# A change to a kernel

A Trainium2 kernel in raw Bass. Each change is traced through the code before it is run; then its result is given, and at the end why.

## The inputs

From the reference program:

~~~python
kernel_name = 'mk_dlrm_tower_d1_rec_r8_d7e81d'
~~~

The reference program's inputs, by name, type and shape:

~~~text
dense_ctx: float32 [512, 16]
ids: int32 [512, 32]
tbl_0: float32 [1000, 256]
tbl_1: float32 [1000, 256]
tbl_2: float32 [1250, 256]
tbl_3: float32 [12500, 256]
tbl_4: float32 [1000, 256]
tbl_5: float32 [1000, 256]
tbl_6: float32 [1000, 256]
tbl_7: float32 [1000, 256]
tbl_8: float32 [1250, 256]
tbl_9: float32 [1250, 256]
tbl_10: float32 [12500, 256]
tbl_11: float32 [1250, 256]
tbl_12: float32 [1000, 256]
tbl_13: float32 [1000, 256]
tbl_14: float32 [12500, 256]
tbl_15: float32 [12500, 256]
tbl_16: float32 [1000, 256]
tbl_17: float32 [12500, 256]
tbl_18: float32 [12500, 256]
tbl_19: float32 [1000, 256]
tbl_20: float32 [1250, 256]
tbl_21: float32 [12500, 256]
tbl_22: float32 [1250, 256]
tbl_23: float32 [12500, 256]
tbl_24: float32 [1250, 256]
tbl_25: float32 [1000, 256]
tbl_26: float32 [1000, 256]
tbl_27: float32 [1250, 256]
tbl_28: float32 [1250, 256]
tbl_29: float32 [1000, 256]
tbl_30: float32 [1250, 256]
tbl_31: float32 [1250, 256]
W_top1: float32 [512, 512]
b_top1: float32 [512]
W_top2: float32 [512, 256]
b_top2: float32 [256]
W_top3: float32 [256, 1]
~~~

## The kernel

This version passes the check below.

~~~python
from contextlib import ExitStack
import concourse.bass as bass
from concourse import mybir
F32 = mybir.dt.float32
F32R = mybir.dt.float32r
I32 = mybir.dt.int32
ALU = mybir.AluOpType
ACT = mybir.ActivationFunctionType
P = 128
QUAD = 32
def table_bases(rows):
    bases, at = [], 0
    for r in rows:
        bases.append(at)
        at += r
    return bases
def dlrm_tower(nc, ids, row_base, tables, dense_t, identity, w1_pairs, w1_dense, b1, w2, b2, w3, out):
    BATCH, F = ids.shape
    D = tables.shape[1]
    H1 = w1_pairs.shape[2]
    H2 = w2.shape[1]
    ND = dense_t.shape[0]
    SPT = P // F
    TILES = BATCH // SPT
    TPU, TPQ, TPC = 2, 4, P // SPT
    UPC, QPC = TPC // TPU, TPC // TPQ
    CHUNKS = TILES // TPC
    KD = D // P
    JJ = F // (P // QUAD)
    N1, N2 = H1 // P, H2 // P
    SPLIT_TILES = 4 * TPQ
    LAG = TPU + 1
    IDX_GROUP = TPQ
    EARLY_QUADS = 6
    L1_STEP, L2_STEP, L3_STEP = 6, 23, 27
    L1_PACE = 5
    L1_MATMULS = N1 * (JJ + 1)
    MOVE_UNIT = 2 * EARLY_QUADS + 1
    H1_UNIT, H2_UNIT, Y_UNIT = L2_STEP // TPU - 1, L3_STEP // TPU - 1, L3_STEP // TPU
    FILLERS = 16
    BLOCKS, ACT_BLOCKS = 16, 6
    MOVES = 3
    assert D == 2 * P and F == QUAD and H1 == 4 * P and TILES == P and L1_STEP + 2 * L1_MATMULS // L1_PACE < L2_STEP
    with ExitStack() as ctx:
        def sb(name, shape, dt=F32):
            return ctx.enter_context(nc.sbuf_tensor(name, shape, dt))
        def psum(name, shape):
            return ctx.enter_context(nc.psum_tensor(name, shape, F32))
        def sem(name):
            return ctx.enter_context(nc.semaphore(name))
        ids_sb = sb("ids_sb", [TILES, P], I32)
        ids_first = sb("ids_first", [P, IDX_GROUP], I32)
        ids_f = sb("ids_f", [TILES, P])
        base_sb = sb("base_sb", [P, 1])
        idx = sb("idx", [P, TILES + TPC], I32)
        idx_now = sb("idx_now", [P, TPC], I32)
        ident = sb("ident", [P, P])
        rows = sb("rows", [P, TPC, D])
        hi_lo = sb("hi_lo", [P, SPLIT_TILES * KD, 2, P], F32R)
        hi_hi = sb("hi_hi", [P, 2, TPQ, P])
        sums = sb("sums", [P, TPC, P])
        pairs = sb("pairs", [P, JJ, P])
        w1_sb = sb("w1_sb", [P, JJ, H1])
        w1d_sb = sb("w1d_sb", [ND, H1])
        dense_sb = sb("dense_sb", [ND, BATCH])
        b1_sb = sb("b1_sb", [P, N1])
        w2_sb = sb("w2_sb", [P, N1, H2])
        b2_sb = sb("b2_sb", [P, N2])
        w3_sb = sb("w3_sb", [P, N2])
        h1 = sb("h1", [P, N1, P])
        h2 = sb("h2", [P, N2, P])
        y = sb("y", [1, BATCH])
        turned = psum("turned", [P, 2, TPU * KD, P])
        gram = psum("gram", [P, 2, TPQ, 2, P])
        p1 = psum("p1", [P, N1, P])
        p2 = psum("p2", [P, 4, P])
        ids_in = sem("ids_in")
        ids_first_in = sem("ids_first_in")
        base_in = sem("base_in")
        ident_in = sem("ident_in")
        weights_in = sem("weights_in")
        ids_float = sem("ids_float")
        ids_turned = sem("ids_turned")
        idx_made = sem("idx_made")
        idx_ready = sem("idx_ready")
        row_in = [sem(f"row_in{s}") for s in range(TPC)]
        units_turned = sem("units_turned")
        units_rounded = sem("units_rounded")
        units_split = sem("units_split")
        quads_multiplied = sem("quads_multiplied")
        quads_copied = sem("quads_copied")
        quads_summed = sem("quads_summed")
        moved_act = sem("moved_act")
        moved_dve = sem("moved_dve")
        p1_done = sem("p1_done")
        h1_ready = sem("h1_ready")
        p2_done = sem("p2_done")
        h2_ready = sem("h2_ready")
        p3_done = sem("p3_done")
        y_ready = sem("y_ready")
        out_done = sem("out_done")
        SPLIT_START, SUM_START, MUL_START = 2, 2, SPLIT_TILES // TPQ
        WEIGHT_DMAS = 7
        block = ctx.enter_context(nc.Block())
        def move_pairs(copy, part, blocks):
            t0, t1 = ((0, EARLY_QUADS * TPQ), (EARLY_QUADS * TPQ, TPC))[part // 2]
            half = len(blocks) // 2
            blocks = (blocks[:half], blocks[half:], blocks)[part]
            for m in blocks:
                g, q = m // (P // QUAD), m % (P // QUAD)
                src = sums[QUAD * g:QUAD * (g + 1), t0:t1, QUAD * g + JJ * q:QUAD * g + JJ * (q + 1)]
                dst = pairs[QUAD * q:QUAD * (q + 1), :, SPT * t0 + g:SPT * t1:SPT].rearrange("p j t -> p t j")
                last = copy(dst, src)
            return last
        def split_part(u, which):
            at = (u * TPU % SPLIT_TILES) * KD
            return hi_lo[:, at:at + TPU * KD, which, :]
        def last_p1(n):
            return gram[:, n // 2, n % 2 * TPU, 0, :]
        def last_p2(n):
            return (p1, p2)[n][:, 0, :]
        last_p3 = turned[0:1, 0, 0, :]
        @block.sync
        def _(sp):
            with nc.allow_non_contiguous_dma(reason="4 tiles' ids, so that the first gathers can start"):
                sp.dma_start(ids_first[:, :], ids[0:IDX_GROUP * SPT, :].rearrange("(t b) f -> (b f) t", b=SPT)
                             ).then_inc(ids_first_in, 16)
            sp.dma_start(ids_sb[:, :], ids.rearrange("(t b) f -> t (b f)", b=SPT)).then_inc(ids_in, 16)
            sp.dma_start(w1_sb[:, :, :], w1_pairs).then_inc(weights_in, 16)
            sp.dma_start(w2_sb[:, :, :], w2.rearrange("(k p) n -> p k n", p=P)).then_inc(weights_in, 16)
            sp.wait_ge(y_ready, 1 + CHUNKS)
            sp.dma_start(out, y[:, :]).then_inc(out_done, 16)
            sp.wait_ge(out_done, 16)
        @block.gpsimd
        def _(pool):
            with pool.Fori(0, CHUNKS) as c:
                for s in range(TPC):
                    if s % IDX_GROUP == 0:
                        pool.wait_ge(idx_ready, c * (TPC // IDX_GROUP) + s // IDX_GROUP + 1)
                        nc.gpsimd.nop(nofuse=True)
                    pool.indirect_dma_start(rows[:, s, :], None, tables,
                                            bass.IndirectOffsetOnAxis(idx_now[:, s:s + 1], 0)).then_inc(row_in[s], 16)
        @block.tensor
        def _(pe):
            def turn(c, t):
                unit = c * UPC + t // TPU
                if t % TPU == 0:
                    pe.wait_ge(units_split, unit + 1)
                pe.wait_ge(row_in[t], c * 16 + 16)
                for kd in range(KD):
                    last = nc.tensor.transpose(turned[:, t // TPU % 2, t % TPU * KD + kd, :],
                                               rows[:, t, kd * P:(kd + 1) * P], ident[:, :])
                if t % TPU == TPU - 1:
                    last.then_inc(units_turned, 1)
            def multiply(c, t):
                if t % TPU == 0:
                    pe.wait_ge(units_split, c * UPC + (SPLIT_START + t // TPU + 1))
                if t % TPQ == 0:
                    pe.wait_ge(quads_summed, c * QPC + t // TPQ + 1)
                for kd in range(KD):
                    at = (t % SPLIT_TILES) * KD + kd
                    last = nc.tensor.matmul(gram[:, t // TPQ % 2, t % TPQ, :, :].rearrange("p a b -> p (a b)"),
                                            hi_lo[:, at, 0, :], hi_lo[:, at, :, :].rearrange("p a b -> p (a b)"),
                                            start=(kd == 0), stop=(kd == KD - 1))
                if t % TPQ == TPQ - 1:
                    last.then_inc(quads_multiplied, 1)
            def first_layer(c, m0, m1):
                for m in range(m0, min(m1, L1_MATMULS)):
                    if m == 0:
                        pe.wait_ge(weights_in, 16 * WEIGHT_DMAS)
                        pe.wait_ge(moved_act, c * MOVES + MOVES)
                        pe.wait_ge(moved_dve, c * MOVES + MOVES)
                    n, k = m // (JJ + 1), m % (JJ + 1)
                    cols = slice(n * P, (n + 1) * P)
                    if k == 0:
                        nc.tensor.matmul(p1[:, n, :], w1d_sb[:, cols], dense_sb[:, bass.ds(c * P, P)],
                                         start=True, stop=False)
                        continue
                    last = nc.tensor.matmul(p1[:, n, :], w1_sb[:, k - 1, cols], pairs[:, k - 1, :],
                                            start=False, stop=(k == JJ))
                    if m == L1_MATMULS - 1:
                        last.then_inc(p1_done, 1)
            def second_layer(c, n):
                if n == 0:
                    pe.wait_ge(h1_ready, c + 1)
                    pe.wait_ge(y_ready, c + 1)
                for k in range(N1):
                    last = nc.tensor.matmul(p2[:, n, :], w2_sb[:, k, n * P:(n + 1) * P], h1[:, k, :],
                                            start=(k == 0), stop=(k == N1 - 1))
                if n == N2 - 1:
                    last.then_inc(p2_done, 1)
            def third_layer(c):
                pe.wait_ge(h2_ready, c + 1)
                for k in range(N2):
                    last = nc.tensor.matmul(p2[0:1, 2, :], w3_sb[:, k:k + 1], h2[:, k, :],
                                            start=(k == 0), stop=(k == N2 - 1))
                last.then_inc(p3_done, 1)
            def chunk(c, first):
                for t in range(TPC):
                    turn(c, t)
                    if t >= LAG:
                        multiply(c, t - LAG)
                    elif not first:
                        multiply(c - 1, t - LAG + TPC)
                    if not first and t >= L1_STEP:
                        first_layer(c - 1, (t - L1_STEP) * L1_PACE // 2, (t - L1_STEP + 1) * L1_PACE // 2)
                    if not first and L2_STEP <= t < L2_STEP + N2:
                        second_layer(c - 1, t - L2_STEP)
                    if not first and t == L3_STEP:
                        third_layer(c - 1)
            nc.tensor.sem_inc(quads_multiplied, MUL_START)
            nc.tensor.sem_inc(p1_done, 1)
            pe.wait_ge(ident_in, 16)
            pe.wait_ge(ids_float, 1)
            nc.tensor.transpose(p2[:, 3, :], ids_f[:, :], ident[:, :]).then_inc(ids_turned, 1)
            chunk(0, True)
            with pe.Fori(1, CHUNKS) as c:
                chunk(c, False)
            c = CHUNKS - 1
            for t in range(TPC - LAG, TPC):
                multiply(c, t)
            for _ in range(FILLERS):
                nc.tensor.matmul(turned[:, 0, 0:2, :].rearrange("p a b -> p (a b)"), hi_lo[:, 0, 0, :],
                                 hi_lo[:, 0, :, :].rearrange("p a b -> p (a b)"), start=True, stop=True)
            pe.wait_ge(moved_act, c * MOVES + MOVES)
            pe.wait_ge(moved_dve, c * MOVES + MOVES)
            for n in range(N1):
                cols = slice(n * P, (n + 1) * P)
                nc.tensor.matmul(last_p1(n), w1d_sb[:, cols], dense_sb[:, c * P:(c + 1) * P], start=True, stop=False)
                for k in range(JJ):
                    last = nc.tensor.matmul(last_p1(n), w1_sb[:, k, cols], pairs[:, k, :],
                                            start=False, stop=(k == JJ - 1))
                last.then_inc(p1_done, 1)
            pe.wait_ge(y_ready, c + 1)
            for k in range(N1):
                pe.wait_ge(h1_ready, c + k + 1)
                for n in range(N2):
                    last = nc.tensor.matmul(last_p2(n), w2_sb[:, k, n * P:(n + 1) * P], h1[:, k, :],
                                            start=(k == 0), stop=(k == N1 - 1))
                    if k == N1 - 1:
                        last.then_inc(p2_done, 1)
            for k in range(N2):
                pe.wait_ge(h2_ready, c + k + 1)
                last = nc.tensor.matmul(last_p3, w3_sb[:, k:k + 1], h2[:, k, :], start=(k == 0), stop=(k == N2 - 1))
            last.then_inc(p3_done, 1)
        @block.scalar
        def _(act):
            def copy(dst, src):
                return nc.scalar.activation(dst, src, ACT.Copy)
            def round_unit(c, u):
                if u % 2 == 0:
                    act.wait_ge(quads_multiplied, c * QPC + u // 2 + 1)
                act.wait_ge(units_turned, c * UPC + u + 1)
                copy(split_part(u, 0), turned[:, u % 2, :, :]).then_inc(units_rounded, 1)
            def copy_quad(c, q):
                act.wait_ge(quads_summed, c * QPC + q + 1)
                act.wait_ge(quads_multiplied, c * QPC + (MUL_START + q + 1))
                copy(hi_hi[:, q % 2, :, :], gram[:, q % 2, :, 0, :]).then_inc(quads_copied, 1)
            def move(c, part):
                if part == 0:
                    act.wait_ge(p1_done, c + 1)
                act.wait_ge(quads_summed, c * QPC + (SUM_START + (EARLY_QUADS, QPC)[part // 2]))
                move_pairs(copy, part, range(0, ACT_BLOCKS)).then_inc(moved_act, 1)
            def finish_h1(c):
                act.wait_ge(weights_in, 16 * WEIGHT_DMAS)
                act.wait_ge(p1_done, c + 2)
                for n in range(N1):
                    last = nc.scalar.activation(h1[:, n, :], p1[:, n, :], ACT.Relu, bias=b1_sb[:, n:n + 1])
                last.then_inc(h1_ready, 1)
            def chunk(c, first):
                for u in range(UPC):
                    if u % 2 == 1 and u >= 3:
                        copy_quad(c, (u - 3) // 2)
                    if u == 1 and not first:
                        copy_quad(c - 1, QPC - 1)
                    round_unit(c, u)
                    if u == 1 and not first:
                        move(c - 1, 2)
                    if u == H1_UNIT and not first:
                        finish_h1(c - 1)
                    if MOVE_UNIT <= u < MOVE_UNIT + 2:
                        move(c, u - MOVE_UNIT)
            act.dma_start(base_sb[:, :], row_base).then_inc(base_in, 16)
            act.dma_start(ident[:, :], identity).then_inc(ident_in, 16)
            act.dma_start(dense_sb[:, :], dense_t).then_inc(weights_in, 16)
            act.dma_start(w1d_sb[:, :], w1_dense).then_inc(weights_in, 16)
            act.dma_start(b1_sb[:, :], b1).then_inc(weights_in, 16)
            act.dma_start(b2_sb[:, :], b2).then_inc(weights_in, 16)
            act.dma_start(w3_sb[:, :], w3).then_inc(weights_in, 16)
            chunk(0, True)
            with act.Fori(1, CHUNKS) as c:
                chunk(c, False)
            copy_quad(CHUNKS - 1, QPC - 1)
            move(CHUNKS - 1, 2)
        @block.vector
        def _(dve):
            def split_unit(c, u):
                dve.wait_ge(units_rounded, c * UPC + u + 1)
                nc.vector.tensor_tensor(split_part(u, 1), turned[:, u % 2, :, :], split_part(u, 0).bitcast(F32),
                                        ALU.subtract).then_inc(units_split, 1)
            def renew_idx(c, g):
                nc.vector.tensor_copy(idx_now[:, g * IDX_GROUP:(g + 1) * IDX_GROUP],
                                      idx[:, bass.ds(c * TPC + (TPC + g * IDX_GROUP), IDX_GROUP)]
                                      ).then_inc(idx_ready, 1)
            def sum_quad(c, q, first):
                if not first and q == 0:
                    dve.wait_ge(moved_act, c * MOVES - 1)
                if not first and q == EARLY_QUADS:
                    dve.wait_ge(moved_act, c * MOVES)
                dve.wait_ge(quads_copied, c * QPC + q + 1)
                nc.vector.scalar_tensor_tensor(out=sums[:, q * TPQ:(q + 1) * TPQ, :], in0=hi_hi[:, q % 2, :, :],
                                               scalar=0.5, in1=gram[:, q % 2, :, 1, :], op0=ALU.mult,
                                               op1=ALU.add).then_inc(quads_summed, 1)
            def move(c, part):
                if part == 0:
                    dve.wait_ge(p1_done, c + 1)
                dve.wait_ge(quads_summed, c * QPC + (SUM_START + (EARLY_QUADS, QPC)[part // 2]))
                move_pairs(nc.vector.tensor_copy, part, range(ACT_BLOCKS, BLOCKS)).then_inc(moved_dve, 1)
            def finish_h2(c):
                dve.wait_ge(weights_in, 16 * WEIGHT_DMAS)
                dve.wait_ge(p2_done, c + 1)
                for n in range(N2):
                    last = nc.vector.tensor_scalar(h2[:, n, :], p2[:, n, :], b2_sb[:, n:n + 1], 0.0, ALU.add, ALU.max)
                last.then_inc(h2_ready, 1)
            def finish_y(c):
                dve.wait_ge(p3_done, c + 1)
                nc.vector.tensor_copy(y[:, bass.ds(c * P, P)], p2[0:1, 2, :]).then_inc(y_ready, 1)
            def chunk(c, first):
                for u in range(UPC):
                    if u % 2 == 1 and u >= 3:
                        sum_quad(c, (u - 3) // 2, first)
                    if u == 1 and not first:
                        sum_quad(c - 1, QPC - 1, False)
                    split_unit(c, u)
                    if (u + 1) * TPU % IDX_GROUP == 0:
                        renew_idx(c, (u + 1) * TPU // IDX_GROUP - 1)
                    if u == 1 and not first:
                        move(c - 1, 2)
                    if u == H2_UNIT and not first:
                        finish_h2(c - 1)
                    if MOVE_UNIT <= u < MOVE_UNIT + 2:
                        move(c, u - MOVE_UNIT)
                    if u == Y_UNIT and not first:
                        finish_y(c - 1)
            nc.vector.sem_inc(units_split, SPLIT_START)
            nc.vector.sem_inc(quads_summed, SUM_START)
            nc.vector.sem_inc(y_ready, 1)
            nc.vector.memset(idx[:, TILES:], 0)
            dve.wait_ge(base_in, 16)
            dve.wait_ge(ids_first_in, 16)
            nc.vector.tensor_scalar(idx_now[:, 0:IDX_GROUP], ids_first[:, :], base_sb[:, 0:1], None,
                                    ALU.add).then_inc(idx_ready, 1)
            dve.wait_ge(ids_in, 16)
            nc.vector.tensor_copy(ids_f[:, :], ids_sb[:, :]).then_inc(ids_float, 1)
            dve.wait_ge(ids_turned, 1)
            nc.vector.tensor_scalar(idx[:, 0:TILES], p2[:, 3, :], base_sb[:, 0:1], None, ALU.add).then_inc(idx_made, 1)
            dve.wait_ge(idx_made, 1)
            nc.vector.tensor_copy(idx_now[:, IDX_GROUP:], idx[:, IDX_GROUP:TPC]
                                  ).then_inc(idx_ready, TPC // IDX_GROUP - 1)
            chunk(0, True)
            with dve.Fori(1, CHUNKS) as c:
                chunk(c, False)
            sum_quad(CHUNKS - 1, QPC - 1, False)
            move(CHUNKS - 1, 2)
            c = CHUNKS - 1
            for n in range(N1):
                dve.wait_ge(p1_done, c + n + 2)
                nc.vector.tensor_scalar(h1[:, n, :], last_p1(n), b1_sb[:, n:n + 1], 0.0, ALU.add,
                                        ALU.max).then_inc(h1_ready, 1)
            for n in range(N2):
                dve.wait_ge(p2_done, c + n + 1)
                nc.vector.tensor_scalar(h2[:, n, :], last_p2(n), b2_sb[:, n:n + 1], 0.0, ALU.add,
                                        ALU.max).then_inc(h2_ready, 1)
            dve.wait_ge(p3_done, c + 1)
            nc.vector.tensor_copy(y[:, c * P:], last_p3).then_inc(y_ready, 1)
def kernel(**inputs):
    import numpy as np
    import concourse.bacc as bacc
    from concourse.bass_utils import run_bass_kernel_spmd
    ids = np.asarray(inputs["ids"])
    fields = ids.shape[1]
    tables = [np.asarray(inputs[f"tbl_{f}"]) for f in range(fields)]
    w1, w2, w3 = (np.asarray(inputs[f"W_top{n}"]) for n in (1, 2, 3))
    n_pairs = fields * (fields - 1) // 2
    row_base = np.tile(np.array(table_bases([len(t) for t in tables]), np.float32), P // fields)[:, None]
    i, j = np.indices((fields, fields))
    a, b = np.minimum(i, j), np.maximum(i, j)
    row = np.where(i == j, n_pairs, a * fields - a * (a + 1) // 2 + b - a - 1)
    padded = np.concatenate([w1[:n_pairs], np.zeros((1, w1.shape[1]), w1.dtype)])
    order = row.reshape(fields, P // QUAD, -1).transpose(1, 0, 2).reshape(P, -1)
    arrays = {
        "ids": ids,
        "row_base": row_base,
        "tables": np.concatenate(tables),
        "dense_t": np.ascontiguousarray(np.asarray(inputs["dense_ctx"]).T),
        "identity": np.eye(P, dtype=np.float32),
        "w1_pairs": padded[order],
        "w1_dense": w1[n_pairs:],
        "b1": np.ascontiguousarray(np.asarray(inputs["b_top1"]).reshape(-1, P).T),
        "w2": w2,
        "b2": np.ascontiguousarray(np.asarray(inputs["b_top2"]).reshape(-1, P).T),
        "w3": np.ascontiguousarray(w3[:, 0].reshape(-1, P).T),
    }
    nc = bacc.Bacc("TRN2", target_bir_lowering=False, num_devices=1)
    args = [nc.dram_tensor(name, a.shape, mybir.dt.from_np(a.dtype), kind="ExternalInput").ap()
            for name, a in arrays.items()]
    out = nc.dram_tensor("out", (1, ids.shape[0]), F32, kind="ExternalOutput").ap()
    dlrm_tower(nc, *args, out)
    result = run_bass_kernel_spmd(nc, [arrays], core_ids=[0]).results[0]["out"]
    return result.reshape(-1, 1)
~~~

## The check

Each version is built for the chip and then run in the instruction-level simulator with its race detector on. The run must end, and the outputs must be finite and agree with the reference within bounds. A version can fail by a data race, a semaphore race, a deadlock, NaN or inf, wrong values, a read of memory that it has not written, or a refusal by the build. The simulator fills memory that was never written with NaN and refuses most reads of bytes that still belong to an earlier tile.

## Change 1, to the kernel above

~~~diff
--- before.py
+++ after.py
@@ -14,33 +14,45 @@
         bases.append(at)
         at += r
     return bases
-def dlrm_tower(nc, ids, row_base, tables, dense_t, identity, w1_pairs, w1_dense, b1, w2, b2, w3, out):
-    BATCH, F = ids.shape
+def dlrm_tower(nc, ids, row_base, tables, ids_small, small_tables, small_rows, spread, dense_t, identity,
+               w1_pairs, w1_dense, b1, w2, b2, w3, out):
+    FPG, SMALL = P // QUAD, ids_small.shape[0]
+    GPF = ids.shape[2]
+    F = FPG * GPF + SMALL
     D = tables.shape[1]
+    BATCH = ids_small.shape[1]
     H1 = w1_pairs.shape[2]
     H2 = w2.shape[1]
     ND = dense_t.shape[0]
     SPT = P // F
-    TILES = BATCH // SPT
-    TPU, TPQ, TPC = 2, 4, P // SPT
-    UPC, QPC = TPC // TPU, TPC // TPQ
-    CHUNKS = TILES // TPC
+    TPQ, TPG = 4, QUAD // SPT
+    GPC, TPC = P // QUAD, P // SPT
+    QPG, QPC = TPG // TPQ, TPC // TPQ
+    STEPS = GPC * GPF
+    PARTS = GPF + 1
+    SMALL_AT = 3
+    CHUNKS = BATCH // P
+    GROUPS = CHUNKS * GPC
     KD = D // P
-    JJ = F // (P // QUAD)
+    JJ = F // FPG
     N1, N2 = H1 // P, H2 // P
-    SPLIT_TILES = 4 * TPQ
-    LAG = TPU + 1
-    IDX_GROUP = TPQ
-    EARLY_QUADS = 6
-    L1_STEP, L2_STEP, L3_STEP = 6, 23, 27
+    VP, VC = small_rows.shape
+    LOADS = 4
+    HOT_SLOTS = 4
+    LOOKUP_LAG = 2
+    EARLY_QUADS = 4
+    TILES_AT = ([], [0, 1], [2], [3], [4, 5], [6, 7], [])
+    QUAD_AT = (4, 6)
+    L1_STEP, L2_STEP, L3_STEP = 8, 24, 27
     L1_PACE = 5
     L1_MATMULS = N1 * (JJ + 1)
-    MOVE_UNIT = 2 * EARLY_QUADS + 1
-    H1_UNIT, H2_UNIT, Y_UNIT = L2_STEP // TPU - 1, L3_STEP // TPU - 1, L3_STEP // TPU
+    EARLY_STEP = GPF * (EARLY_QUADS // QPG + 1) + 1
+    LATE_STEP = GPF - 1
+    H1_STEP, H2_STEP, Y_STEP = L2_STEP - 1, L2_STEP + N2 - 1, L3_STEP
     FILLERS = 16
     BLOCKS, ACT_BLOCKS = 16, 6
     MOVES = 3
-    assert D == 2 * P and F == QUAD and H1 == 4 * P and TILES == P and L1_STEP + 2 * L1_MATMULS // L1_PACE < L2_STEP
+    assert D == 2 * P and F == QUAD and H1 == 4 * P and L1_STEP + 2 * L1_MATMULS // L1_PACE < L2_STEP
     with ExitStack() as ctx:
         def sb(name, shape, dt=F32):
             return ctx.enter_context(nc.sbuf_tensor(name, shape, dt))
@@ -48,15 +60,24 @@
             return ctx.enter_context(nc.psum_tensor(name, shape, F32))
         def sem(name):
             return ctx.enter_context(nc.semaphore(name))
-        ids_sb = sb("ids_sb", [TILES, P], I32)
-        ids_first = sb("ids_first", [P, IDX_GROUP], I32)
-        ids_f = sb("ids_f", [TILES, P])
-        base_sb = sb("base_sb", [P, 1])
-        idx = sb("idx", [P, TILES + TPC], I32)
-        idx_now = sb("idx_now", [P, TPC], I32)
+        ids_sb = sb("ids_sb", [P, GROUPS, GPF], I32)
+        base_sb = sb("base_sb", [P, GPF])
+        idx = sb("idx", [P, (GROUPS + GPC) * GPF], I32)
+        idx_now = sb("idx_now", [P, STEPS], I32)
+        ids_small_sb = sb("ids_small_sb", [SMALL, BATCH], I32)
+        ids_small_r = sb("ids_small_r", [SMALL, BATCH], F32R)
+        spread_sb = sb("spread_sb", [SMALL, SMALL, VP])
+        spread_r = sb("spread_r", [SMALL, SMALL, VP], F32R)
+        small_rows_sb = sb("small_rows_sb", [VP, VC])
+        ids_all = sb("ids_all", [VP, SMALL, BATCH])
+        small_sb = sb("small_sb", [VP, SMALL, VC, D])
+        small_hi = sb("small_hi", [VP, HOT_SLOTS, D], F32R)
+        small_lo = sb("small_lo", [VP, HOT_SLOTS, D], F32R)
+        one_hot = sb("one_hot", [VP, HOT_SLOTS, BATCH], F32R)
+        looked_up = sb("looked_up", [P, KD, SMALL, BATCH])
         ident = sb("ident", [P, P])
-        rows = sb("rows", [P, TPC, D])
-        hi_lo = sb("hi_lo", [P, SPLIT_TILES * KD, 2, P], F32R)
+        rows = sb("rows", [P, STEPS, D])
+        hi_lo = sb("hi_lo", [P, 2, KD, 2, QUAD * F], F32R)
         hi_hi = sb("hi_hi", [P, 2, TPQ, P])
         sums = sb("sums", [P, TPC, P])
         pairs = sb("pairs", [P, JJ, P])
@@ -70,23 +91,30 @@
         h1 = sb("h1", [P, N1, P])
         h2 = sb("h2", [P, N2, P])
         y = sb("y", [1, BATCH])
-        turned = psum("turned", [P, 2, TPU * KD, P])
+        turned = psum("turned", [P, 2, 2 * KD, P])
         gram = psum("gram", [P, 2, TPQ, 2, P])
         p1 = psum("p1", [P, N1, P])
         p2 = psum("p2", [P, 4, P])
         ids_in = sem("ids_in")
-        ids_first_in = sem("ids_first_in")
         base_in = sem("base_in")
+        small_ids_in = sem("small_ids_in")
+        small_in = [sem(f"small_in{n}") for n in range(LOADS)]
         ident_in = sem("ident_in")
         weights_in = sem("weights_in")
-        ids_float = sem("ids_float")
-        ids_turned = sem("ids_turned")
         idx_made = sem("idx_made")
         idx_ready = sem("idx_ready")
-        row_in = [sem(f"row_in{s}") for s in range(TPC)]
-        units_turned = sem("units_turned")
-        units_rounded = sem("units_rounded")
-        units_split = sem("units_split")
+        small_ids_ready = sem("small_ids_ready")
+        ids_spread = sem("ids_spread")
+        ids_all_ready = sem("ids_all_ready")
+        small_rounded = sem("small_rounded")
+        small_split = sem("small_split")
+        small_used = sem("small_used")
+        looked_act = sem("looked_act")
+        looked_dve = sem("looked_dve")
+        row_in = [sem(f"row_in{s}") for s in range(STEPS)]
+        turned_ready = sem("turned_ready")
+        parts_rounded = sem("parts_rounded")
+        parts_split = sem("parts_split")
         quads_multiplied = sem("quads_multiplied")
         quads_copied = sem("quads_copied")
         quads_summed = sem("quads_summed")
@@ -99,7 +127,7 @@
         p3_done = sem("p3_done")
         y_ready = sem("y_ready")
         out_done = sem("out_done")
-        SPLIT_START, SUM_START, MUL_START = 2, 2, SPLIT_TILES // TPQ
+        SUM_START, MUL_START = 2, 2 * QPG
         WEIGHT_DMAS = 7
         block = ctx.enter_context(nc.Block())
         def move_pairs(copy, part, blocks):
@@ -112,20 +140,36 @@
                 dst = pairs[QUAD * q:QUAD * (q + 1), :, SPT * t0 + g:SPT * t1:SPT].rearrange("p j t -> p t j")
                 last = copy(dst, src)
             return last
-        def split_part(u, which):
-            at = (u * TPU % SPLIT_TILES) * KD
-            return hi_lo[:, at:at + TPU * KD, which, :]
+        def gathered_part(g, j, which):
+            part = hi_lo[:, g % 2, :, which, :].rearrange("p k (b f) -> p k b f", f=F)
+            return part[:, :, :, j * FPG:(j + 1) * FPG]
+        def small_part(g, which):
+            return hi_lo[:, g % 2, :, which, :].rearrange("p k (b f) -> p k b f", f=F)[:, :, :, F - SMALL:]
+        def turned_rows(s):
+            return turned[:, s % 2, 0:KD, :].rearrange("p k (f b) -> p k b f", f=FPG)
+        def looked_rows(c, g):
+            return looked_up[:, :, :, bass.ds(c * P + g * QUAD, QUAD)].rearrange("p k f b -> p k b f")
+        def part_at(j):
+            return j if j < SMALL_AT else j + 1
+        def lookup_bank(kd):
+            return gram[:, 0, kd * 2:kd * 2 + 2, :, :].rearrange("p t a b -> p (t a b)")
+        def spread_bank(k):
+            bank = (turned[0:VP, 0, :, :], turned[0:VP, 1, :, :], p1[0:VP, :, :], p2[0:VP, :, :])[k]
+            return bank.rearrange("p a b -> p (a b)")
         def last_p1(n):
-            return gram[:, n // 2, n % 2 * TPU, 0, :]
+            return gram[:, n // 2, n % 2 * (TPQ // 2), 0, :]
         def last_p2(n):
             return (p1, p2)[n][:, 0, :]
         last_p3 = turned[0:1, 0, 0, :]
         @block.sync
         def _(sp):
-            with nc.allow_non_contiguous_dma(reason="4 tiles' ids, so that the first gathers can start"):
-                sp.dma_start(ids_first[:, :], ids[0:IDX_GROUP * SPT, :].rearrange("(t b) f -> (b f) t", b=SPT)
-                             ).then_inc(ids_first_in, 16)
-            sp.dma_start(ids_sb[:, :], ids.rearrange("(t b) f -> t (b f)", b=SPT)).then_inc(ids_in, 16)
+            sp.dma_start(ids_sb[:, :, :], ids).then_inc(ids_in, 16)
+            for k in range(SMALL):
+                for n in range(LOADS):
+                    if k:
+                        sp.wait_ge(small_in[n], 16 * k)
+                    pieces = slice(n * (VC // LOADS), (n + 1) * (VC // LOADS))
+                    sp.dma_start(small_sb[:, k, pieces, :], small_tables[k, :, pieces, :]).then_inc(small_in[n], 16)
             sp.dma_start(w1_sb[:, :, :], w1_pairs).then_inc(weights_in, 16)
             sp.dma_start(w2_sb[:, :, :], w2.rearrange("(k p) n -> p k n", p=P)).then_inc(weights_in, 16)
             sp.wait_ge(y_ready, 1 + CHUNKS)
@@ -134,36 +178,48 @@
         @block.gpsimd
         def _(pool):
             with pool.Fori(0, CHUNKS) as c:
-                for s in range(TPC):
-                    if s % IDX_GROUP == 0:
-                        pool.wait_ge(idx_ready, c * (TPC // IDX_GROUP) + s // IDX_GROUP + 1)
+                for s in range(STEPS):
+                    if s % GPF == 0:
+                        pool.wait_ge(idx_ready, c * GPC + s // GPF + 1)
                         nc.gpsimd.nop(nofuse=True)
                     pool.indirect_dma_start(rows[:, s, :], None, tables,
                                             bass.IndirectOffsetOnAxis(idx_now[:, s:s + 1], 0)).then_inc(row_in[s], 16)
         @block.tensor
         def _(pe):
-            def turn(c, t):
-                unit = c * UPC + t // TPU
-                if t % TPU == 0:
-                    pe.wait_ge(units_split, unit + 1)
-                pe.wait_ge(row_in[t], c * 16 + 16)
+            def turn(c, s, first):
+                g, j = s // GPF, s % GPF
+                if not (first and g == 0):
+                    before = PARTS * g + (part_at(j - 2) if j >= 2 else part_at(j - 2 + GPF) - PARTS)
+                    pe.wait_ge(parts_split, c * (PARTS * GPC) + before + 1)
+                elif j >= 2:
+                    pe.wait_ge(parts_split, j - 1)
+                pe.wait_ge(row_in[s], c * 16 + 16)
                 for kd in range(KD):
-                    last = nc.tensor.transpose(turned[:, t // TPU % 2, t % TPU * KD + kd, :],
-                                               rows[:, t, kd * P:(kd + 1) * P], ident[:, :])
-                if t % TPU == TPU - 1:
-                    last.then_inc(units_turned, 1)
-            def multiply(c, t):
-                if t % TPU == 0:
-                    pe.wait_ge(units_split, c * UPC + (SPLIT_START + t // TPU + 1))
+                    last = nc.tensor.transpose(turned[:, s % 2, kd, :], rows[:, s, kd * P:(kd + 1) * P], ident[:, :])
+                last.then_inc(turned_ready, 1)
+            def multiply(c, g, t):
+                if t == 0:
+                    pe.wait_ge(parts_split, (c * GPC + g + 1) * PARTS)
                 if t % TPQ == 0:
-                    pe.wait_ge(quads_summed, c * QPC + t // TPQ + 1)
+                    pe.wait_ge(quads_summed, c * QPC + QPG * g + t // TPQ + 1)
+                cols = slice(t * P, (t + 1) * P)
                 for kd in range(KD):
-                    at = (t % SPLIT_TILES) * KD + kd
-                    last = nc.tensor.matmul(gram[:, t // TPQ % 2, t % TPQ, :, :].rearrange("p a b -> p (a b)"),
-                                            hi_lo[:, at, 0, :], hi_lo[:, at, :, :].rearrange("p a b -> p (a b)"),
-                                            start=(kd == 0), stop=(kd == KD - 1))
+                    last = nc.tensor.matmul(gram[:, t // TPQ, t % TPQ, :, :], hi_lo[:, g % 2, kd, 0, cols],
+                                            hi_lo[:, g % 2, kd, :, cols], start=(kd == 0), stop=(kd == KD - 1))
                 if t % TPQ == TPQ - 1:
                     last.then_inc(quads_multiplied, 1)
+            def look_up(k, first):
+                for v in range(VC):
+                    slot = v % HOT_SLOTS
+                    pe.wait_ge(small_split, k * VC + v + 1)
+                    for part, operand in enumerate((small_hi, small_lo)):
+                        for kd in range(KD):
+                            if v == 0 and part == 0 and not first:
+                                pe.wait_ge((looked_act, looked_dve)[kd], k)
+                            last = nc.tensor.matmul(lookup_bank(kd), operand[:, slot, kd * P:(kd + 1) * P],
+                                                    one_hot[:, slot, :], start=(v == 0 and part == 0),
+                                                    stop=(v == VC - 1 and part == 1))
+                    last.then_inc(small_used, 1)
             def first_layer(c, m0, m1):
                 for m in range(m0, min(m1, L1_MATMULS)):
                     if m == 0:
@@ -196,32 +252,45 @@
                                             start=(k == 0), stop=(k == N2 - 1))
                 last.then_inc(p3_done, 1)
             def chunk(c, first):
-                for t in range(TPC):
-                    turn(c, t)
-                    if t >= LAG:
-                        multiply(c, t - LAG)
-                    elif not first:
-                        multiply(c - 1, t - LAG + TPC)
-                    if not first and t >= L1_STEP:
-                        first_layer(c - 1, (t - L1_STEP) * L1_PACE // 2, (t - L1_STEP + 1) * L1_PACE // 2)
-                    if not first and L2_STEP <= t < L2_STEP + N2:
-                        second_layer(c - 1, t - L2_STEP)
-                    if not first and t == L3_STEP:
+                for s in range(STEPS):
+                    g, j = s // GPF, s % GPF
+                    if not (first and g == 0):
+                        turn(c, s, first)
+                        for t in TILES_AT[j]:
+                            if g:
+                                multiply(c, g - 1, t)
+                            else:
+                                multiply(c - 1, GPC - 1, t)
+                    if not first and s >= L1_STEP:
+                        first_layer(c - 1, (s - L1_STEP) * L1_PACE // 2, (s - L1_STEP + 1) * L1_PACE // 2)
+                    if not first and L2_STEP <= s < L2_STEP + N2:
+                        second_layer(c - 1, s - L2_STEP)
+                    if not first and s == L3_STEP:
                         third_layer(c - 1)
             nc.tensor.sem_inc(quads_multiplied, MUL_START)
             nc.tensor.sem_inc(p1_done, 1)
+            pe.wait_ge(small_ids_ready, 2)
+            for k in range(SMALL):
+                nc.tensor.matmul(spread_bank(k), spread_r[:, k, :], ids_small_r[:, :],
+                                 start=True, stop=True).then_inc(ids_spread, 1)
+            look_up(0, True)
             pe.wait_ge(ident_in, 16)
-            pe.wait_ge(ids_float, 1)
-            nc.tensor.transpose(p2[:, 3, :], ids_f[:, :], ident[:, :]).then_inc(ids_turned, 1)
+            pe.wait_ge(ids_all_ready, SMALL)
+            for j in range(GPF):
+                turn(0, j, True)
+            with pe.Fori(1, SMALL) as k:
+                look_up(k, False)
+            pe.wait_ge(looked_act, SMALL)
+            pe.wait_ge(looked_dve, SMALL)
             chunk(0, True)
             with pe.Fori(1, CHUNKS) as c:
                 chunk(c, False)
             c = CHUNKS - 1
-            for t in range(TPC - LAG, TPC):
-                multiply(c, t)
+            for t in range(TPG):
+                multiply(c, GPC - 1, t)
             for _ in range(FILLERS):
-                nc.tensor.matmul(turned[:, 0, 0:2, :].rearrange("p a b -> p (a b)"), hi_lo[:, 0, 0, :],
-                                 hi_lo[:, 0, :, :].rearrange("p a b -> p (a b)"), start=True, stop=True)
+                nc.tensor.matmul(turned[:, 0, 0:2, :].rearrange("p a b -> p (a b)"), hi_lo[:, 0, 0, 0, 0:P],
+                                 hi_lo[:, 0, 0, 0, 0:2 * P], start=True, stop=True)
             pe.wait_ge(moved_act, c * MOVES + MOVES)
             pe.wait_ge(moved_dve, c * MOVES + MOVES)
             for n in range(N1):
@@ -247,11 +316,14 @@
         def _(act):
             def copy(dst, src):
                 return nc.scalar.activation(dst, src, ACT.Copy)
-            def round_unit(c, u):
-                if u % 2 == 0:
-                    act.wait_ge(quads_multiplied, c * QPC + u // 2 + 1)
-                act.wait_ge(units_turned, c * UPC + u + 1)
-                copy(split_part(u, 0), turned[:, u % 2, :, :]).then_inc(units_rounded, 1)
+            def round_gather(c, s):
+                g, j = s // GPF, s % GPF
+                if j == 0:
+                    act.wait_ge(quads_multiplied, c * QPC + QPG * (g + 1))
+                act.wait_ge(turned_ready, c * STEPS + s + 1)
+                copy(gathered_part(g, j, 0), turned_rows(s)).then_inc(parts_rounded, 1)
+            def round_small(c, g):
+                copy(small_part(g, 0), looked_rows(c, g)).then_inc(parts_rounded, 1)
             def copy_quad(c, q):
                 act.wait_ge(quads_summed, c * QPC + q + 1)
                 act.wait_ge(quads_multiplied, c * QPC + (MUL_START + q + 1))
@@ -267,41 +339,81 @@
                 for n in range(N1):
                     last = nc.scalar.activation(h1[:, n, :], p1[:, n, :], ACT.Relu, bias=b1_sb[:, n:n + 1])
                 last.then_inc(h1_ready, 1)
+            def copy_ids(k):
+                act.wait_ge(ids_spread, k + 1)
+                copy(ids_all[:, k, :], spread_bank(k)).then_inc(ids_all_ready, 1)
+            def round_small_table(k, first):
+                for v in range(VC):
+                    if v % (VC // LOADS) == 0:
+                        act.wait_ge(small_in[v * LOADS // VC], k * 16 + 16)
+                    if not (first and v < HOT_SLOTS):
+                        act.wait_ge(small_used, k * VC + (v - HOT_SLOTS + 1))
+                    copy(small_hi[:, v % HOT_SLOTS, :], small_sb[:, k, v, :]
+                         if first else small_sb[:, bass.ds(k, 1), v, :]).then_inc(small_rounded, 1)
+                    if v == LOOKUP_LAG and not first:
+                        copy_looked(k - 1)
+            def copy_looked(k):
+                act.wait_ge(small_used, k * VC + VC)
+                copy(looked_up[:, 0, bass.ds(k, 1), :], lookup_bank(0)).then_inc(looked_act, 1)
             def chunk(c, first):
-                for u in range(UPC):
-                    if u % 2 == 1 and u >= 3:
-                        copy_quad(c, (u - 3) // 2)
-                    if u == 1 and not first:
-                        copy_quad(c - 1, QPC - 1)
-                    round_unit(c, u)
-                    if u == 1 and not first:
+                for s in range(STEPS):
+                    g, j = s // GPF, s % GPF
+                    if j == SMALL_AT:
+                        round_small(c, g)
+                    if j in QUAD_AT and not (first and g == 0):
+                        q = QUAD_AT.index(j)
+                        if g:
+                            copy_quad(c, QPG * (g - 1) + q)
+                        else:
+                            copy_quad(c - 1, QPG * (GPC - 1) + q)
+                    if not (first and g == 0):
+                        round_gather(c, s)
+                    if s == LATE_STEP and not first:
                         move(c - 1, 2)
-                    if u == H1_UNIT and not first:
+                    if s == H1_STEP and not first:
                         finish_h1(c - 1)
-                    if MOVE_UNIT <= u < MOVE_UNIT + 2:
-                        move(c, u - MOVE_UNIT)
+                    if EARLY_STEP <= s < EARLY_STEP + 2:
+                        move(c, s - EARLY_STEP)
             act.dma_start(base_sb[:, :], row_base).then_inc(base_in, 16)
+            act.dma_start(ids_small_sb[:, :], ids_small).then_inc(small_ids_in, 16)
+            act.dma_start(spread_sb[:, :, :], spread).then_inc(small_ids_in, 16)
+            act.dma_start(small_rows_sb[:, :], small_rows).then_inc(small_ids_in, 16)
             act.dma_start(ident[:, :], identity).then_inc(ident_in, 16)
             act.dma_start(dense_sb[:, :], dense_t).then_inc(weights_in, 16)
             act.dma_start(w1d_sb[:, :], w1_dense).then_inc(weights_in, 16)
             act.dma_start(b1_sb[:, :], b1).then_inc(weights_in, 16)
             act.dma_start(b2_sb[:, :], b2).then_inc(weights_in, 16)
             act.dma_start(w3_sb[:, :], w3).then_inc(weights_in, 16)
+            for k in range(SMALL):
+                copy_ids(k)
+            round_small_table(0, True)
+            for j in range(GPF):
+                round_gather(0, j)
+            with act.Fori(1, SMALL) as k:
+                round_small_table(k, False)
+            copy_looked(SMALL - 1)
+            act.wait_ge(looked_act, SMALL)
+            act.wait_ge(looked_dve, SMALL)
             chunk(0, True)
             with act.Fori(1, CHUNKS) as c:
                 chunk(c, False)
+            copy_quad(CHUNKS - 1, QPC - 2)
             copy_quad(CHUNKS - 1, QPC - 1)
             move(CHUNKS - 1, 2)
         @block.vector
         def _(dve):
-            def split_unit(c, u):
-                dve.wait_ge(units_rounded, c * UPC + u + 1)
-                nc.vector.tensor_tensor(split_part(u, 1), turned[:, u % 2, :, :], split_part(u, 0).bitcast(F32),
-                                        ALU.subtract).then_inc(units_split, 1)
+            def split_gather(c, s):
+                g, j = s // GPF, s % GPF
+                dve.wait_ge(parts_rounded, c * (PARTS * GPC) + (PARTS * g + part_at(j) + 1))
+                nc.vector.tensor_tensor(gathered_part(g, j, 1), turned_rows(s), gathered_part(g, j, 0).bitcast(F32),
+                                        ALU.subtract).then_inc(parts_split, 1)
+            def split_small(c, g):
+                dve.wait_ge(parts_rounded, c * (PARTS * GPC) + (PARTS * g + SMALL_AT + 1))
+                nc.vector.tensor_tensor(small_part(g, 1), looked_rows(c, g), small_part(g, 0).bitcast(F32),
+                                        ALU.subtract).then_inc(parts_split, 1)
             def renew_idx(c, g):
-                nc.vector.tensor_copy(idx_now[:, g * IDX_GROUP:(g + 1) * IDX_GROUP],
-                                      idx[:, bass.ds(c * TPC + (TPC + g * IDX_GROUP), IDX_GROUP)]
-                                      ).then_inc(idx_ready, 1)
+                nc.vector.tensor_copy(idx_now[:, g * GPF:(g + 1) * GPF],
+                                      idx[:, bass.ds(c * STEPS + (STEPS + g * GPF), GPF)]).then_inc(idx_ready, 1)
             def sum_quad(c, q, first):
                 if not first and q == 0:
                     dve.wait_ge(moved_act, c * MOVES - 1)
@@ -325,41 +437,73 @@
             def finish_y(c):
                 dve.wait_ge(p3_done, c + 1)
                 nc.vector.tensor_copy(y[:, bass.ds(c * P, P)], p2[0:1, 2, :]).then_inc(y_ready, 1)
+            def split_small_table(k, first):
+                for v in range(VC):
+                    slot = v % HOT_SLOTS
+                    if not (first and v < HOT_SLOTS):
+                        dve.wait_ge(small_used, k * VC + (v - HOT_SLOTS + 1))
+                    nc.vector.tensor_scalar(one_hot[:, slot, :], ids_all[:, bass.ds(k, 1), :],
+                                            small_rows_sb[:, v:v + 1], None, ALU.is_equal)
+                    dve.wait_ge(small_rounded, k * VC + v + 1)
+                    nc.vector.tensor_tensor(small_lo[:, slot, :], small_sb[:, bass.ds(k, 1), v, :],
+                                            small_hi[:, slot, :].bitcast(F32), ALU.subtract).then_inc(small_split, 1)
+                    if v == LOOKUP_LAG and not first:
+                        copy_looked(k - 1)
+            def copy_looked(k):
+                dve.wait_ge(small_used, k * VC + VC)
+                nc.vector.tensor_copy(looked_up[:, 1, bass.ds(k, 1), :], lookup_bank(1)).then_inc(looked_dve, 1)
             def chunk(c, first):
-                for u in range(UPC):
-                    if u % 2 == 1 and u >= 3:
-                        sum_quad(c, (u - 3) // 2, first)
-                    if u == 1 and not first:
-                        sum_quad(c - 1, QPC - 1, False)
-                    split_unit(c, u)
-                    if (u + 1) * TPU % IDX_GROUP == 0:
-                        renew_idx(c, (u + 1) * TPU // IDX_GROUP - 1)
-                    if u == 1 and not first:
+                for s in range(STEPS):
+                    g, j = s // GPF, s % GPF
+                    if j == SMALL_AT:
+                        split_small(c, g)
+                    if j in QUAD_AT and not (first and g == 0):
+                        q = QUAD_AT.index(j)
+                        if g:
+                            sum_quad(c, QPG * (g - 1) + q, first)
+                        else:
+                            sum_quad(c - 1, QPG * (GPC - 1) + q, False)
+                    if not (first and g == 0):
+                        split_gather(c, s)
+                        if j == GPF - 1:
+                            renew_idx(c, g)
+                    if s == LATE_STEP and not first:
                         move(c - 1, 2)
-                    if u == H2_UNIT and not first:
+                    if s == H2_STEP and not first:
                         finish_h2(c - 1)
-                    if MOVE_UNIT <= u < MOVE_UNIT + 2:
-                        move(c, u - MOVE_UNIT)
-                    if u == Y_UNIT and not first:
+                    if EARLY_STEP <= s < EARLY_STEP + 2:
+                        move(c, s - EARLY_STEP)
+                    if s == Y_STEP and not first:
                         finish_y(c - 1)
-            nc.vector.sem_inc(units_split, SPLIT_START)
             nc.vector.sem_inc(quads_summed, SUM_START)
             nc.vector.sem_inc(y_ready, 1)
-            nc.vector.memset(idx[:, TILES:], 0)
+            nc.vector.memset(idx[:, GROUPS * GPF:], 0)
+            dve.wait_ge(ids_in, 16)
             dve.wait_ge(base_in, 16)
-            dve.wait_ge(ids_first_in, 16)
-            nc.vector.tensor_scalar(idx_now[:, 0:IDX_GROUP], ids_first[:, :], base_sb[:, 0:1], None,
-                                    ALU.add).then_inc(idx_ready, 1)
-            dve.wait_ge(ids_in, 16)
-            nc.vector.tensor_copy(ids_f[:, :], ids_sb[:, :]).then_inc(ids_float, 1)
-            dve.wait_ge(ids_turned, 1)
-            nc.vector.tensor_scalar(idx[:, 0:TILES], p2[:, 3, :], base_sb[:, 0:1], None, ALU.add).then_inc(idx_made, 1)
+            nc.vector.tensor_tensor(idx_now[:, 0:GPF], ids_sb[:, 0, :], base_sb[:, :], ALU.add).then_inc(idx_ready, 1)
+            nc.vector.tensor_tensor(idx[:, 0:GROUPS * GPF].rearrange("p (g j) -> p g j", j=GPF), ids_sb[:, :, :],
+                                    base_sb[:, None, :].broadcast_to([P, GROUPS, GPF]), ALU.add).then_inc(idx_made, 1)
+            dve.wait_ge(small_ids_in, 48)
+            nc.vector.tensor_copy(ids_small_r[:, :], ids_small_sb[:, :]).then_inc(small_ids_ready, 1)
+            nc.vector.tensor_copy(spread_r[:, :, :], spread_sb[:, :, :]).then_inc(small_ids_ready, 1)
             dve.wait_ge(idx_made, 1)
-            nc.vector.tensor_copy(idx_now[:, IDX_GROUP:], idx[:, IDX_GROUP:TPC]
-                                  ).then_inc(idx_ready, TPC // IDX_GROUP - 1)
+            nc.vector.tensor_copy(idx_now[:, GPF:], idx[:, GPF:STEPS]).then_inc(idx_ready, GPC - 1)
+            dve.wait_ge(ids_all_ready, SMALL)
+            split_small_table(0, True)
+            for j in range(GPF):
+                dve.wait_ge(parts_rounded, j + 1)
+                nc.vector.tensor_tensor(gathered_part(0, j, 1), turned_rows(j), gathered_part(0, j, 0).bitcast(F32),
+                                        ALU.subtract).then_inc(parts_split, 1)
+            renew_idx(0, 0)
+            with dve.Fori(1, SMALL) as k:
+                split_small_table(k, False)
+            copy_looked(SMALL - 1)
+            dve.wait_ge(looked_act, SMALL)
+            dve.wait_ge(looked_dve, SMALL)
             chunk(0, True)
             with dve.Fori(1, CHUNKS) as c:
                 chunk(c, False)
+            sum_quad(CHUNKS - 1, QPC - 2, False)
             sum_quad(CHUNKS - 1, QPC - 1, False)
             move(CHUNKS - 1, 2)
             c = CHUNKS - 1
@@ -377,21 +521,34 @@
     import numpy as np
     import concourse.bacc as bacc
     from concourse.bass_utils import run_bass_kernel_spmd
+    n_small, pieces = 4, 8
     ids = np.asarray(inputs["ids"])
-    fields = ids.shape[1]
+    batch, fields = ids.shape
     tables = [np.asarray(inputs[f"tbl_{f}"]) for f in range(fields)]
     w1, w2, w3 = (np.asarray(inputs[f"W_top{n}"]) for n in (1, 2, 3))
     n_pairs = fields * (fields - 1) // 2
-    row_base = np.tile(np.array(table_bases([len(t) for t in tables]), np.float32), P // fields)[:, None]
-    i, j = np.indices((fields, fields))
+    by_size = sorted(range(fields), key=lambda f: len(tables[f]))
+    small = sorted(by_size[:n_small])
+    gathered = [f for f in range(fields) if f not in small]
+    at = np.array(gathered + small)
+    v = len(tables[small[0]])
+    assert all(len(tables[f]) == v for f in small) and v % pieces == 0 and v // pieces <= P
+    per_gather = P // QUAD
+    ids_gathered = ids[:, gathered].reshape(batch // QUAD, QUAD, -1, per_gather).transpose(3, 1, 0, 2)
+    base = np.array(table_bases([len(tables[f]) for f in gathered]), np.float32)
+    i, j = np.meshgrid(at, at, indexing="ij")
     a, b = np.minimum(i, j), np.maximum(i, j)
     row = np.where(i == j, n_pairs, a * fields - a * (a + 1) // 2 + b - a - 1)
     padded = np.concatenate([w1[:n_pairs], np.zeros((1, w1.shape[1]), w1.dtype)])
     order = row.reshape(fields, P // QUAD, -1).transpose(1, 0, 2).reshape(P, -1)
     arrays = {
-        "ids": ids,
-        "row_base": row_base,
-        "tables": np.concatenate(tables),
+        "ids": np.ascontiguousarray(ids_gathered.reshape(P, batch // QUAD, -1)),
+        "row_base": np.repeat(base.reshape(-1, per_gather).T, QUAD, axis=0),
+        "tables": np.concatenate([tables[f] for f in gathered]),
+        "ids_small": np.ascontiguousarray(ids[:, small].T),
+        "small_tables": np.stack([tables[f] for f in small]).reshape(n_small, v // pieces, pieces, -1),
+        "small_rows": np.arange(v, dtype=np.float32).reshape(-1, pieces),
+        "spread": np.repeat(np.eye(n_small, dtype=np.float32)[:, :, None], v // pieces, axis=2),
         "dense_t": np.ascontiguousarray(np.asarray(inputs["dense_ctx"]).T),
         "identity": np.eye(P, dtype=np.float32),
         "w1_pairs": padded[order],
@@ -404,7 +561,7 @@
     nc = bacc.Bacc("TRN2", target_bir_lowering=False, num_devices=1)
     args = [nc.dram_tensor(name, a.shape, mybir.dt.from_np(a.dtype), kind="ExternalInput").ap()
             for name, a in arrays.items()]
-    out = nc.dram_tensor("out", (1, ids.shape[0]), F32, kind="ExternalOutput").ap()
+    out = nc.dram_tensor("out", (1, batch), F32, kind="ExternalOutput").ap()
     dlrm_tower(nc, *args, out)
     result = run_bass_kernel_spmd(nc, [arrays], core_ids=[0]).results[0]["out"]
     return result.reshape(-1, 1)
~~~

### Trace

1. The hunks, in the diff's order.
- Constants: F=32 is split into 28 gathered fields (GPF=7, FPG=4) and SMALL=4. STEPS=28, GPC=4, TPG=8, QPG=2, QPC=8, PARTS=8, SMALL_AT=3, VC=8, BATCH=512, CHUNKS=4, GROUPS=16.
- Buffers: `ids_all`, `small_sb`, `small_hi`, `small_lo`, `one_hot`, `looked_up` and `spread_*` are added. `hi_lo` is reshaped to [P,2,KD,2,1024].
- Semaphores: `small_*`, `ids_spread`, `ids_all_ready`, `looked_*`, `turned_ready`, `parts_rounded` and `parts_split` are added; the `units_*` ones go.
- Helpers: `gathered_part`, `small_part`, `turned_rows`, `looked_rows`, `part_at`, `lookup_bank`, `spread_bank`.
- SP: table loads in four pieces per table.
- Pool: 28 gathers per chunk.
- PE: `turn`, `multiply`, `look_up`, and a prologue that turns group 0.
- ACT: `round_gather`, `round_small`, table rounding, `copy_looked`, and a prologue.
- DVE: `split_gather`, `split_small`, one-hot building, index building, and a prologue.
- Host: field order and the new arrays.

2. Space. The large per-partition entries in KiB are: hi_lo 32, small_sb 32, rows 28, sums 16, w1 16, looked_up 16, ids_all 8, one_hot 8, small_hi and small_lo 8 together. With hi_hi 4, pairs 4, the spread and small-id buffers at most 8, and the layer buffers at an assumed H2 of 256, the total is near 195, against about 208 usable by the Trainium skill's SBUF page. PSUM has turned 2 banks, gram 4, p1 1, p2 1, which makes 8. Both fit.

3. Index path. DVE makes `idx_now[:, 0:GPF]` and increments `idx_ready` by 1, then adds GPC-1=3 for the rest. Pool waits for g+1 in chunk 0, so values 1 to 4 suffice. Is `idx_now` overwritten while a gather uses it? `renew_idx(c, g)` follows the split of j=6, which follows `parts_rounded`, `turned_ready` and `row_in[s]`, so the group's gathers have landed. For c=3 the last read is columns 112 to 139, which the memset wrote. This closes.

4. Spreading ids. Each of four PE matmuls fills one bank (turned 0, turned 1, p1, p2). ACT copies bank k after `ids_spread >= k+1`. PE overwrites turned only after `ids_all_ready >= SMALL`. The operands are float32r written by DVE copies. This closes.

5. Table lookup slots. For k=0, v=4 the ACT and DVE writers wait for `small_used >= 1`, the end of v=0 in the same slot. For k=1, v=0 the value is 8-4+1=5, the end of old v=4 in slot 0. The DVE subtract waits for `small_rounded >= k*8+v+1`, and PE waits for `small_split`. The `one_hot` write comes just before the subtract that carries the increment, on DVE's FIFO. Piece loads: v=0,2,4,6 wait on `small_in[0..3]` for k*16+16, and SP puts one load at a time on each of these semaphores.

6. Does the lookup loop deadlock? At k=1, PE waits for `looked_act >= 1` before v=0. ACT passes v=0,1,2 with `small_used` at 5, 6 and 7, all present since k=0 ended at 8, and then copies at LOOKUP_LAG=2. DVE does the same for bank kd=1. PE is released. After k=3 the explicit `copy_looked(SMALL - 1)` supplies the fourth increment. This closes.

7. New operands. `lookup_bank(kd)` is 2*2*128=512 fp32, one bank. `gathered_part` and `turned_rows` have three free dimensions, k=2, b=32, f=4. `split_gather` has one PSUM input. `ids_all[:, bass.ds(k, 1), :]` keeps a size-1 dimension beside a two-dimensional output with the same 512 elements; the printed lines do not show whether a builder check objects.

8. Turned banks in the prologue. `turn(0, j, True)` at j=2 waits for `parts_split >= 1`, and at j=6 for 5, which are the splits of j=0 and j=4 in the same bank. At g=1, j=0 the formula gives `before` = 8+6-8 = 6, a wait of 7; the prologue splits counted 7 include j=5. Middle trip c=1, g=2, j=4: before=16+2=18, a wait of 32+19=51, the j=2 split. These close.

9. Order of `parts_rounded`. Normally a group counts gathers 0,1,2, then the small part, then gathers 3 to 6, so the small part is the fourth increment. Group 0 of chunk 0 differs: ACT's prologue runs

`for j in range(GPF): round_gather(0, j)`

which makes seven increments before any small part. Inside `chunk(0, True)`, ACT at s=3 runs `round_small(c, g)`, the eighth increment. What does DVE wait for there?

`dve.wait_ge(parts_rounded, c * (PARTS * GPC) + (PARTS * g + SMALL_AT + 1))`

With c=0, g=0 this is 0+0+3+1=4. DVE's own prologue already waited for `parts_rounded` up to j+1=7. The wait is met at once, before `round_small(0, 0)` has incremented anything.

10. Could another wait order the pair? Before the chunk both engines run `wait_ge(looked_act, SMALL)` and `wait_ge(looked_dve, SMALL)`, which order nothing later than the lookup copies. In chunk 0, s=0 to 2 issue nothing on either engine. At s=3 ACT writes `small_part(0, 0)`, which is `hi_lo[:, 0, :, 0, :]` columns F-4 to F-1 of every batch row, while DVE's subtract reads `small_part(g, 0).bitcast(F32)` from the same bytes. ACT and DVE are independent queues, ordered only by semaphores, as the Trainium skill's overview states. Nothing orders the write before the read, on any schedule. No earlier instruction writes those bytes either, since `gathered_part` covers only fields 0 to 27; a DVE that gets there first reads unwritten memory, a later effect of the same missing order.

11. Other groups. Group 1 of chunk 0 waits for 8+4=12: after eight for group 0 come gathers j=0,1,2 (9 to 11) and the small part (12), which matches. Chunk 1, group 0 waits for 36, also correct. The fault is confined to c=0, g=0.

12. Remaining places. PE's `multiply(0, 0, 0)` waits for `parts_split >= 8`, met after `split_small(0, 0)`, so PE does not hang. `round_gather` at c=0, g=2, j=0 waits for `quads_multiplied >= 6`: MUL_START=4 plus the two quads of group 0, issued during group 1 by `TILES_AT`. `multiply` waits on `quads_summed` from SUM_START=2, which covers the two gram halves. These close.

13. Weighing. The certain fault is the unordered ACT write and DVE read of `small_part(0, 0)`, with a threshold of 4 where the prologue already left 7. The count has a single incrementing engine, so a semaphore race is not the natural name. A read of never-written bytes or NaN could follow from it but depends on timing, and a builder refusal of the size-1 shapes is only possible. The forecast is a data race on `hi_lo`.

Verdict before the run: it fails with a data race (chance of passing: 4 in 100).

### Result

The version failed with a data race.

~~~text
RaceCondition: Single-core race (core 0)
READ(hi_lo) without proper synchronization with prior op WRITE(hi_lo) which is Activation instruction #58, but this READ is only synchronized with Activation instructions through #57.
Prior Instruction I-1097 : ACT Activation wait:S[looked_dve]>=4 out=[dt.float32r@hi_lo_set+28:[[8192, 128], [2048, 2], [32, 32], [1, 4]]] in=[dt.float32@looked_up_set:[[4096, 128], [2048, 2], [1, 32], [512, 4]], 0, 1, 0] func=ActivationFunctionType.Copy  update:S[parts_rounded]++1
Current Instruction I-1619 : DVE TensorTensor wait:S[parts_rounded]>=4 out=[dt.float32r@hi_lo_set+1052:[[8192, 128], [2048, 2], [32, 32], [1, 4]]] in=[dt.float32@looked_up_set:[[4096, 128], [2048, 2], [1, 32], [512, 4]], dt.float32@hi_lo_set+28:[[8192, 128], [2048, 2], [32, 32], [1, 4]]] op=AluOpType.subtract  update:S[parts_split]++1
~~~

## Trying a fix

Step 9 of the trace found this fault: the DVE wait `S[parts_rounded]>=4` of I-1619 is met by the seven prologue rounds, while the write at `hi_lo_set+28`, Activation instruction #58, is the eighth increment. For this group alone the threshold must be 8; groups that round inside `chunk` keep theirs.

~~~diff
--- before.py
+++ after.py
@@ -408,6 +408,7 @@
                 nc.vector.tensor_tensor(gathered_part(g, j, 1), turned_rows(s), gathered_part(g, j, 0).bitcast(F32),
                                         ALU.subtract).then_inc(parts_split, 1)
-            def split_small(c, g):
-                dve.wait_ge(parts_rounded, c * (PARTS * GPC) + (PARTS * g + SMALL_AT + 1))
+            def split_small(c, g, first):
+                rounded = PARTS if first and g == 0 else PARTS * g + SMALL_AT + 1
+                dve.wait_ge(parts_rounded, c * (PARTS * GPC) + rounded)
                 nc.vector.tensor_tensor(small_part(g, 1), looked_rows(c, g), small_part(g, 0).bitcast(F32),
                                         ALU.subtract).then_inc(parts_split, 1)
@@ -457,5 +458,5 @@
                     g, j = s // GPF, s % GPF
                     if j == SMALL_AT:
-                        split_small(c, g)
+                        split_small(c, g, first)
                     if j in QUAD_AT and not (first and g == 0):
                         q = QUAD_AT.index(j)
~~~

The first small split now waits for all eight rounds of group 0, so the read follows `round_small(0, 0)`. ACT reaches that eighth increment without anything from DVE's chunk, so no cycle forms. The next small split still waits for 12, and PE's waits on `parts_split` see unchanged counts. Later groups recount correctly. The remaining risk is a second fault in the chunk loops, or wrong values, that the stopped run hid. Chance of passing: 86 in 100.

The patched version passed the check.

The run confirms that waiting for 8 at chunk 0, group 0 closes the race and that no second fault, deadlock or wrong value was behind it in the simulator; the patched version was not run on a chip. The patch cures the fault: it adds only the order that the subtract needs on its own operand. It gives up no part of the change and no valid overlap, and the other groups keep their thresholds.

## Why change 1 failed

Where a wait for a count is all that orders a reader after a writer, its threshold must be one that cannot be reached without an increment that shows the write complete, such as the writer's own. The rule comes from the code and the message, and rests on the Trainium skill's overview, by which engines synchronize only through semaphores. Before the change, `round_unit` and `split_unit` went through the units in one order, so a wait for `c * UPC + u + 1` always counted the unit's own round. A chip has the same missing order and could subtract stale bytes; not run there.

The trace in hindsight. Step 9 decided it with 7 increments against a wait of 4, and step 10 excluded any other order; the result bears out both. In step 10, "In chunk 0, s=0 to 2 issue nothing on either engine" holds, and so does "No earlier instruction writes those bytes either". Step 8's wait of 7 does include j=5, as the prologue splits 0 to 6 come first.

Step 7 left a builder objection to the size-1 dimension open; the message from a running program settles that the build accepted it. Step 2's total rested on an assumed H2 of 256. Step 12's claim that its places close agrees with the pass of the patched version.

To carry over. When a prologue hoists some increments of a shared counting semaphore ahead of others, recompute for that first group every wait whose threshold assumes the steady order of increments.
